# A change to a kernel

A Trainium2 kernel in raw Bass. Each change is traced through the code before it is run; then its result is given, and at the end why.

## The inputs

From the reference program:

~~~python
kernel_name = 'mk_conv_seq_d4_conv_nchw16_r4_045031'
~~~

The reference program's inputs, by name, type and shape:

~~~text
x: float32 [16, 16, 32, 32]
L0_conv_pn_g: float32 [1024]
L0_conv_pn_b: float32 [1024]
L0_conv_Wqk_p: float32 [1024, 2048]
L0_conv_Wv_p: float32 [1024, 1024]
L0_conv_conv_p_w: float32 [128, 1, 3, 3]
L0_conv_conv_p_b: float32 [128]
L0_conv_Wout_p: float32 [1024, 1024]
L0_conv_pln_g: float32 [1024]
L0_conv_pln_b: float32 [1024]
L0_conv_Wqk_w: float32 [1024, 2048]
L0_conv_wn_g: float32 [16384]
L0_conv_wn_b: float32 [16384]
L0_conv_Wv_w: float32 [16384, 1024]
L0_conv_conv_w_w: float32 [128, 1, 3, 3]
L0_conv_conv_w_b: float32 [128]
L0_conv_Wout_w: float32 [1024, 16384]
L1_conv_w1: float32 [16, 16, 3, 3]
L1_conv_b1: float32 [16]
L1_conv_w2: float32 [16, 16, 3, 3]
L1_conv_b2: float32 [16]
L2_conv_w1: float32 [16, 16, 3, 3]
L2_conv_b1: float32 [16]
L2_conv_w2: float32 [16, 16, 3, 3]
L2_conv_b2: float32 [16]
L3_conv_alpha_param: float32 []
L3_conv_beta_param: float32 []
~~~

## The kernel

This version passes the check below. Parts that the changes do not touch are left out, as marked.

~~~python
from contextlib import ExitStack
import concourse.bass as bass
from concourse import mybir
F32 = mybir.dt.float32
FR = mybir.dt.float32r
ALU = mybir.AluOpType
ACT = mybir.ActivationFunctionType
AX = mybir.AxisListType
P = 128
B, C, S = 16, 16, 32
HEADS = 8
PS = 8
PPW = S // PS
TOK = B * PPW * PPW
PD = PS * PS * C
WD = S * S * C
DH = PD // HEADS
KC = PD // P
TT = TOK // P
NBLK = TT * HEADS
BL = B // TT
G = 4
RG = S // G
WP = S + 2
ROWF = WP * B
ROW = S * B
NSLOT = 4
SLOTF = KC * 1024
PREFIX = ["q", "V0", "V1", "k", "V2", "V3", "V4", "v", "V5", "V6", "V7", "wq", "wk", "o"]
NV = WD // P // KC
NO = WD // 1024
V_FIRST = 8
STEPS = 10
NCH = 4
SLOTS = STEPS * NCH
LOOP_FROM = NCH + 3
LOOPS = (SLOTS + 1 - LOOP_FROM) // NCH
LOOP_END = LOOP_FROM + NCH * LOOPS
LN_EPS, D_EPS, DT = 1e-5, 1e-6, 0.01
NCONV = 4
WB = 8
WAVES = S // WB
QUAD = 32
def columns(w, layer):
    return (0 if w == 0 else WB * w - 1 - layer), (S if w == WAVES - 1 else WB * (w + 1) - 1 - layer)
def convs_after(s):
    if s == NO - 1:
        return [(WAVES - 1, layer) for layer in range(NCONV)]
    return [(w, s - G + 1 - G * w) for w in range(WAVES - 1) if 0 <= s - G + 1 - G * w < NCONV]
def halo_rows(eng, copy, shifts, w, layer, source, waits, halo_sem):
    a_, b_ = columns(w, layer)
    src, halo = source
    at = slice(a_ * B, b_ * B)
    cols = lambda part, g0, g1, dw: src[part, g0:g1, a_ + dw:b_ + dw, :].rearrange("p g w b -> p g (w b)")
    for semaphore, count in waits:
        eng.wait_ge(semaphore, count)
    for dw in shifts:
        copy(halo[dw * QUAD:(dw + 1) * QUAD, 1:G, at], cols(slice(P - QUAD, P), 0, G - 1, dw)).then_inc(halo_sem, 1)
    for n, dw in enumerate(shifts):
        eng.wait_ge(halo_sem, (w * NCONV + layer) * 2 * len(shifts) + n + 1)
        copy(halo[dw * QUAD:dw * QUAD + C, 0:G - 1, at], cols(slice(0, C), 1, G, dw)).then_inc(halo_sem, 1)
def pairs_done(w, layer, h):
    return (w * NCONV // 2 + layer // 2) * 2 + h + 1
PARAMS = [("pn_g", KC), ("pn_b", KC), ("pln_g", KC), ("pln_b", KC), ("wn_g", P), ("wn_b", P),
# ... lines 65 to 70 left out
NPARAM = _at
UX = ((1, "SV"), (-1, "-SV"))
UY = ((0, "2DV"), (1, "DV"), (-1, "DV"))
UXY = ((2, "DS"), (1, "2DS"), (-1, "-2DS"), (-2, "-DS"))
UYY = ((0, "6DD"), (1, "4DD"), (-1, "4DD"), (2, "DD"), (-2, "DD"))
UXX = ((0, "-2SS"), (2, "SS"), (-2, "SS"))
MATS = ["SV", "-SV", "DV", "2DV", "SS", "-2SS", "DS", "2DS", "-2DS", "-DS", "DD", "4DD", "6DD", "-2DD"]
PW = S + 4
PROW = PW * B
NVM = 2 * len(MATS) * P
def build(nc, x_patch, x_window, x_conv, params, wqk_p, wv_p, wout_p, wqk_w, wv_w, wout_w,
          conv_band, conv_halo, vmats, edge, y_rows, out):
    with ExitStack() as ctx:
        def sb(name, cols):
            return ctx.enter_context(nc.sbuf_tensor(name, [P, cols], F32))
        def sem(name):
            return ctx.enter_context(nc.semaphore(name))
        with ExitStack() as shared:
            vmr = shared.enter_context(nc.sbuf_tensor("vmr", [P, NVM], FR))
            u_parts = shared.enter_context(nc.sbuf_tensor("u_parts", [P, 2 * NCH * PROW], FR))
        ring = sb("ring", NSLOT * SLOTF)
# ... lines 92 to 102 left out
        small = sb("small", 896)
        bank = ctx.enter_context(nc.psum_tensor("bank", [P, 8, 512], F32))
        def par(name):
            a, b = COL[name]
            return prm[:, a:b]
        ident = par("ident")
        slot = [ring[:, r * SLOTF:(r + 1) * SLOTF].rearrange("p (k n) -> p k n", k=KC) for r in range(NSLOT)]
        fl = reg_a[:, :].rearrange("p (k t) -> p k t", k=KC)
        prob = reg_a[:, :].rearrange("p (i k) -> p i k", i=NBLK)
        sq = reg_b[:, :].rearrange("p (k t) -> p k t", k=KC)
        prob_t = reg_b[:, :].rearrange("p (i q) -> p i q", i=NBLK)
        q_t = reg_c[:, :].rearrange("p (h t) -> p h t", h=HEADS)
        rows = reg_c[:, :].rearrange("p (t e) -> p t e", t=TT)
# ... lines 116 to 121 left out
        xa4 = xa[:, :].rearrange("p (g w b) -> p g w b", g=G, b=B)
        xb4 = reg_d[:, :].rearrange("p (g w b) -> p g w b", g=G, b=B)
        at = [0]
        def sm(cols):
            at[0] += cols
            return small[:, at[0] - cols:at[0]]
# ... lines 128 to 133 left out
        logit, lmax, wexp, wwt, omd, fct, line, ds, nds = (sm(2) for _ in range(9))
# ... lines 135 to 137 left out
        wft = sm(KC * 2 * B)
        ld_patch, ld_prm, ld_win, ld_img = sem("ld_patch"), sem("ld_prm"), sem("ld_win"), sem("ld_img")
        ld_slot = [sem(f"ld_slot{r}") for r in range(NSLOT)]
        ld_band, ld_vm = sem("ld_band"), sem("ld_vm")
        pe = {n: sem("pe_" + n) for n in (
            "slot_used", "patch_mean", "patch_var", "win_mean", "pool", "win_var", "pl_mean", "pl_var", "qkv",
            "scores", "vt", "pt", "attn", "out", "ds", "conv", "fld1", "fld2", "edge")}
        ve = {n: sem("ve_" + n) for n in (
            "order", "consts", "patch_part", "patch_centred", "fl", "win_sums", "win_centred", "win_sq_sums", "xw", "pl_sums",
            "pl_sq_sums", "pln", "negmax", "prob", "pf", "dsl", "stage", "conv", "bank_turn", "img",
            "clip1", "clip2", "slope", "outer", "cross", "kh", "cliph", "diff", "clipd", "u", "pad", "fin", "u0", "halo")}
        ac = {n: sem("ac_" + n) for n in (
            "order", "patch_sq", "patch_std", "fl", "win_sq", "win_std", "pl_std", "qkv", "vt", "exp", "pt", "rows",
            "wwk", "wv", "conv", "evac1", "sqr", "lnw", "psq", "w15", "lnd", "inv", "beta", "x3", "hi", "halo")}
        po = {n: sem("po_" + n) for n in ("zero", "stat", "bandz", "vm", "padz", "lo", "cxy", "m", "absum", "hn", "nk")}
        st_rows, ld_u, st_out = sem("st_rows"), [sem(f"ld_u{x}") for x in range(NCH)], sem("st_out")
        block = ctx.enter_context(nc.Block())
        stat = reg_e
        STATF = KC * B + B
        stat_v = [reg_e[:, 1024 + m * STATF:1024 + (m + 1) * STATF] for m in range(4)]
        CB = (RG + 2) * C
        bands = reg_c[:, 0:3 * NCONV * CB].rearrange("p (m n) -> p m n", n=CB)
        hmats = xw[:, 0:2 * NCONV * P].rearrange("p (m n) -> p m n", n=P)
        halo_of = {0: reg_e[:, :].rearrange("p (g n) -> p g n", g=G), 1: reg_f[:, :].rearrange("p (g n) -> p g n", g=G)}
        def halo_source(layer):
            return (xa4, halo_of[0]) if layer % 2 == 0 else (xb4, halo_of[1])
        def halo_waits(w, layer):
            if layer == 0:
                return [(ve["stage"], G * (w + 1)), (po["zero"], 4)]
            before = ve if layer % 2 == 0 else ac
            return [(before["conv"], pairs_done(w, layer - 1, 1))]
        la = [NVM + 2 * NCH * PROW]
        def arena(cols):
            la[0] += cols
            return ring[:, la[0] - cols:la[0]]
        u = [reg_a[:, x * PROW:(x + 1) * PROW] for x in range(3)] + [reg_g[:, 0:PROW]]
        u3 = lambda c: u[c].rearrange("p (w b) -> p w b", b=B)
        x3 = arena(NCH * ROW).rearrange("p (x n) -> p x n", x=NCH)
        edge_m = arena(P)
        dual = lambda cols: [arena(cols) for _ in range(2)]
        u_hi = [u_parts[:, c * PROW:(c + 1) * PROW] for c in range(NCH)]
        u_lo = [u_parts[:, (NCH + c) * PROW:(NCH + c + 1) * PROW] for c in range(NCH)]
        u_in = lambda c: u3(c)[:, 2:S + 2, :]
        vm = ring[:, la[0]:la[0] + NVM]
        fld = dual(5 * ROW)
        sqs = dual(3 * ROW)
        cxy, mxy, slope = dual(ROW), dual(ROW), dual(ROW)
        ab, abs_ = dual(2 * ROW), dual(ROW)
        num = dual(2 * ROW)
        lnw = [arena(ROW)] * 2
        den, inv = dual(2 * ROW), dual(2 * ROW)
        kh = num
        hb, dif = ([reg_b[:, n * ROW:(n + 1) * ROW] for n in ns] for ns in ((0, 1), (2, 3)))
        assert la[0] <= NSLOT * SLOTF
        def result(x):
            return kh[x // 2][:, (x % 2) * ROW:(x % 2 + 1) * ROW]
        def mat(name, first):
            n = MATS.index(name) + (0 if first else len(MATS))
            return vmr[:, n * P:(n + 1) * P]
        def slot_ready(eng, k):
            eng.wait_ge(ld_slot[k % NSLOT], 16 * (k // NSLOT + 1))
        k0 = len(PREFIX)
        k1 = k0 + NV - V_FIRST
        U_PREFIX = V_FIRST + 2
        U_V = U_PREFIX + NV - V_FIRST
        U_ALL = U_V + NO
        released, n_v = [], 0
        for kind in PREFIX:
# ... lines 206 to 213 left out
        def _(sp):
            sp.dma_start(reg_a[:, :], x_patch).then_inc(ld_patch, 16)
            sp.dma_start(xw[:, 0:P * B], x_window).then_inc(ld_win, 16)
            vslot = 0
            for k, kind in enumerate(PREFIX + ["V"] * NSLOT):
                if k >= NSLOT:
                    sp.wait_ge(*released[k - NSLOT])
                if kind in ("q", "k"):
                    n0 = 0 if kind == "q" else PD
# ... lines 223 to 229 left out
                else:
                    src = wv_w[vslot].rearrange("p (k n) -> p k n", k=KC)
                    vslot += 1
                sp.dma_start(slot[k % NSLOT], src).then_inc(ld_slot[k % NSLOT], 16)
            with sp.Fori(1, (NV - V_FIRST) // NSLOT) as i:
                for m in range(NSLOT):
                    sp.wait_ge(pe["slot_used"], i * NSLOT + (U_PREFIX + m - NSLOT + 1))
                    r = (k0 + m) % NSLOT
                    sp.dma_start(ring[:, r * SLOTF:(r + 1) * SLOTF], wv_w[i * NSLOT + (V_FIRST + m)]).then_inc(ld_slot[r], 16)
            with sp.Fori(0, NO // NSLOT) as i:
                for m in range(NSLOT):
                    sp.wait_ge(pe["slot_used"], i * NSLOT + (U_V + m - NSLOT + 1))
                    r = (k1 + m) % NSLOT
                    sp.dma_start(ring[:, r * SLOTF:(r + 1) * SLOTF], wout_w[i * NSLOT + m]).then_inc(ld_slot[r], 16)
            for part, (w, done) in enumerate(((WAVES - 2, columns(WAVES - 2, NCONV - 1)[1]), (WAVES - 1, S))):
                a_ = 0 if part == 0 else columns(WAVES - 1, NCONV - 1)[0]
                for g in range(G):
                    sp.wait_ge(ve["conv"], pairs_done(w, NCONV - 1, g // 2))
                    sp.dma_start(y_rows[:, g * RG:(g + 1) * RG, a_ * B:done * B].rearrange("c r n -> r c n"),
                                 xa4[:, g, 1 + a_:1 + done, :].rearrange("p w b -> p (w b)")).then_inc(st_rows, 16)
                sp.wait_ge(st_rows, 16 * G * (part + 1))
                if part == 0:
                    sp.wait_ge(po["padz"], 2)
                for x in range(NCH):
                    sp.dma_start(u[x][:, (2 + a_) * B:(2 + done) * B],
                                 y_rows[x * 4:(x + 1) * 4, :, a_ * B:done * B].rearrange("c h n -> (c h) n")).then_inc(ld_u[x], 16)
                if part == 0:
                    sp.wait_ge(pe["slot_used"], U_ALL)
                    sp.dma_start(vm, vmats).then_inc(ld_vm, 16)
                    sp.dma_start(edge_m, edge).then_inc(ld_vm, 16)
            for x in range(NCH):
                sp.wait_ge(ve["fin"], x + 1)
                sp.dma_start(out[x * P:(x + 1) * P, :], result(x)).then_inc(st_out, 16)
            sp.wait_ge(st_out, 16 * NCH)
        @block.tensor
        def _(te):
            def used(ins):
                ins.then_inc(pe["slot_used"], 1)
            def all_sum(dst, src, ready, value, signal):
                te.wait_ge(ready, value)
                te.matmul(dst, ones[:, :], src, start=True, stop=True).then_inc(pe[signal], 1)
            def project_t(k, first, between=None):
                slot_ready(te, k)
                for h in range(HEADS):
# ... lines 274 to 280 left out
                            te.wait_ge(ac["fl"], c + 1)
                        ins = te.matmul(bank[:, 4 + n % 2, (h % 2) * TOK:(h % 2 + 1) * TOK],
                                        slot[k % NSLOT][:, c, h * DH:(h + 1) * DH], fl[:, c, :],
                                        start=(c == 0), stop=(c == KC - 1))
                    if h % 2 == 1:
                        ins.then_inc(pe["qkv"], 1)
            def thin(k, lhs, b_, n0, start, stop):
                for c in range(KC):
                    for j in range(4):
                        ins = te.matmul(bank[32 * j:32 * j + 32, b_, n0:n0 + 256], lhs(c),
                                        slot[k % NSLOT][:, c, 256 * j:256 * j + 256],
                                        start=start and c == 0, stop=stop and c == KC - 1, skip_group_check=True)
                return ins
            def v_slot(s):
                k = PREFIX.index(f"V{s}")
                slot_ready(te, k)
                used(thin(k, lambda c: xw[:, (s * KC + c) * B:(s * KC + c) * B + 2 * B], 7, 0, s == 0, False))
# ... lines 298 to 301 left out
            te.wait_ge(ve["win_sums"], 2)
            te.matmul(bank[:, 3, :], par("pool"), reg_g[:, 0:512], start=True, stop=True).then_inc(pe["pool"], 1)
            all_sum(bank[:, 1, 0:TOK], patch_part2, ve["patch_part"], 2, "patch_var")
            def window_sums():
                te.wait_ge(ve["patch_centred"], 1)
                all_sum(bank[:, 0, 0:B], wsq_sum, ve["win_sq_sums"], 1, "win_var")
                all_sum(bank[:, 1, 0:B], pl_sum, ve["pl_sums"], 1, "pl_mean")
# ... lines 309 to 368 left out
            for n in range(4):
# ... lines 370 to 372 left out
                for c in range(HEADS):
                    ins = te.matmul(bank[:, 4 + n % 2, :], pf_t[:, t * HEADS + c, :],
                                    slot[ko % NSLOT][:, c, half * 512:(half + 1) * 512], start=(c == 0), stop=(c == HEADS - 1))
                ins.then_inc(pe["out"], 1)
            te.wait_ge(ve["dsl"], 2)
            te.matmul(bank[:, 3, 0:64], reg_b[:, 0:P], ident.rearrange("p (g b) -> p g b", g=G)[:, :, 0:B],
                      start=True, stop=True).then_inc(pe["ds"], 1)
            with te.Fori(0, (NV - V_FIRST) // NSLOT) as i:
                for m in range(NSLOT):
                    te.wait_ge(ld_slot[(k0 + m) % NSLOT], i * 16 + 16 * ((k0 + m) // NSLOT + 1))
                    te.wait_ge(po["stat"], i * NSLOT + (m + 1))
                    used(thin(k0 + m, lambda c: stat_v[m][:, c * B:(c + 2) * B], 7, 0, False, False))
            def conv(w, layer):
                a_, b_ = columns(w, layer)
                src, halo = halo_source(layer)
                out_ = lambda g: bank[:, g, 0:(b_ - a_) * B]
                for g in range(G):
                    if layer % 2:
                        te.wait_ge(ac["conv"], pairs_done(w, layer - 1, g // 2))
                    elif layer:
                        te.wait_ge(ve["conv"], pairs_done(w, layer - 1, g // 2))
                    elif w:
                        te.wait_ge(ve["conv"], pairs_done(w - 1, NCONV - 1, g // 2))
                    for dw in range(3):
                        te.matmul(out_(g), bands[:, layer * 3 + dw, C:C + P],
                                  src[:, g, a_ + dw:b_ + dw, :], start=(dw == 0), stop=False)
                te.wait_ge(ac["halo"], 2 * (w * NCONV + layer + 1))
                te.wait_ge(ve["halo"], 4 * (w * NCONV + layer + 1))
                for g in range(G):
                    te.matmul(out_(g), hmats[0:6 * C, layer + (NCONV if g == G - 1 else 0), :], halo[0:6 * C, g, a_ * B:b_ * B],
                              start=False, stop=True).then_inc(pe["conv"], 1)
            for s_ in range(NO):
                i, m = s_ // NSLOT, s_ % NSLOT
                te.wait_ge(ld_slot[(k1 + m) % NSLOT], 16 * i + 16 * ((k1 + m) // NSLOT + 1))
                te.wait_ge(ve["bank_turn"], s_ + 1)
                used(thin(k1 + m, lambda c: wft[:, c * 2 * B:(c + 1) * 2 * B], 4 + m, 0, True, True))
                for w, layer in convs_after(s_):
                    if layer == 0:
                        te.wait_ge(ve["stage"], G * (w + 1))
                    if (w, layer) == (0, 0):
                        te.wait_ge(ld_band, 16 * (RG + 9))
                    conv(w, layer)
            def stencil(dst, c, first, terms, ends):
                last = None
                for part in (u_hi[c], u_lo[c]):
                    p3 = part.rearrange("p (w b) -> p w b", b=B)
                    for n, (off, m) in enumerate(terms):
                        last = te.matmul(dst, mat(m, first), p3[:, 2 + off:2 + off + S, :],
                                         start=(part is u_hi[c] and n == 0),
                                         stop=(part is u_lo[c] and n == len(terms) - 1 and not ends))
                    if ends:
                        last = te.matmul(dst.rearrange("p (w b) -> p w b", b=B)[:, 0:S:S - 1, :], mat(ends, first),
                                         p3[:, 2:S + 2:S - 1, :], start=False, stop=part is u_lo[c])
                return last
            def fields(k, c, first, wait):
                b1 = 5 * (c % 2)
                te.wait_ge(po["lo"], k + 1)
                if wait:
                    te.wait_ge(ac["evac1"], k - 1)
                stencil(bank[:, b1, :], c, first, UX, None)
                stencil(bank[:, b1 + 1, :], c, first, UY, None)
                stencil(bank[:, b1 + 2, :], c, first, UXY, None).then_inc(pe["fld1"], 1)
                if wait or c:
                    te.wait_ge(ve["clip2"], k)
                stencil(bank[:, 3, :], c, first, UYY, "-2DD")
                stencil(bank[:, 4, :], c, first, UXX, None).then_inc(pe["fld2"], 1)
            te.wait_ge(po["vm"], 1)
            te.wait_ge(ld_vm, 32)
            te.wait_ge(ve["conv"], pairs_done(WAVES - 1, NCONV - 1, 1))
            for k in range(4):
                fields(k, k, True, k >= 2)
            with te.Fori(1, STEPS) as i:
                for c in range(NCH):
                    fields(i * NCH + c, c, False, True)
            te.wait_ge(ve["clip2"], SLOTS)
            for x in range(NCH):
                te.wait_ge(ve["pad"], SLOTS - NCH + x + 1)
                te.matmul(bank[:, x, :], edge_m, u_in(x), start=True, stop=True).then_inc(pe["edge"], 1)
        @block.vector
        def _(v):
            n_order = [0]
            def then(ins):
                n_order[0] += 1
                ins.then_inc(ve["order"], 1)
                v.wait_ge(ve["order"], n_order[0])
            def kb(row, k):
                return row.unsqueeze(1).to_broadcast([P, k, row.shape[1]])
# ... lines 460 to 609 left out
            v.tensor_tensor(wft, t1, t2, ALU.add).then_inc(ve["bank_turn"], NSLOT)
            def conv(w, layer):
                a_, b_ = columns(w, layer)
                for h in range(2):
                    v.wait_ge(pe["conv"], (w * NCONV + layer) * G + 2 * h + 2)
                    xv = xa4[:, 2 * h:2 * h + 2, 1 + a_:1 + b_, :]
                    v.scalar_tensor_tensor(
                        xv, bank[:, 2 * h:2 * h + 2, 0:(b_ - a_) * B].rearrange("p g (w b) -> p g w b", b=B),
                        par("conv_b")[:, layer:layer + 1], xv, ALU.add, ALU.add).then_inc(ve["conv"], 1)
# ... lines 619 to 628 left out
                    halo_rows(v, v.tensor_copy, (1, 2), w, layer, halo_source(layer), halo_waits(w, layer), ve["halo"])
                    if layer % 2:
                        conv(w, layer)
            def f(par_, n, m=1):
                return fld[par_][:, n * ROW:(n + m) * ROW]
            def both_ends(c, col, step, apart):
                at = u3(c)[:, col:col + 1, :]
                return bass.AP(at.tensor, at.offset, [at.ap[0], [apart * B, 2], [step * B, 2], [1, B]])
            def slot_step(k, q, c, new, old, end, first=False):
                n = 1 - q
                if new:
                    v.wait_ge(ac["evac1"], k)
                    v.tensor_scalar(f(n, 0, 3), f(n, 0, 3), 10.0, -10.0, ALU.min, ALU.max).then_inc(ve["clip1"], 1)
                if end:
                    v.wait_ge(ac["beta"], k - 2)
                    v.scalar_tensor_tensor(dif[n], kh[n][:, 0:ROW], par("alpha"), hb[n],
                                           ALU.mult, ALU.add).then_inc(ve["diff"], 1)
                if new:
                    v.wait_ge(pe["fld2"], k)
                    v.tensor_scalar(f(n, 3, 2), bank[:, 3:5, :].rearrange("p x n -> p (x n)"), 10.0, -10.0,
                                    ALU.min, ALU.max).then_inc(ve["clip2"], 1)
                if end:
                    v.wait_ge(ve["diff"], k - 2)
                    v.tensor_scalar(dif[n], dif[n], 1.0, -1.0, ALU.min, ALU.max).then_inc(ve["clipd"], 1)
                if new:
                    v.wait_ge(ac["sqr"], k)
                    v.scalar_tensor_tensor(slope[n], sqs[n][:, 0:ROW], 1.0, sqs[n][:, ROW:2 * ROW],
                                           ALU.add, ALU.add).then_inc(ve["slope"], 1)
                if end:
                    v.wait_ge(ve["clipd"], k - 2)
                    if first:
                        v.wait_ge(ac["x3"], k - 2)
                    v.scalar_tensor_tensor(u_in(c), dif[n].rearrange("p (w b) -> p w b", b=B), DT, u_in(c),
                                           ALU.mult, ALU.add).then_inc(ve["u"], 1)
                if old:
                    v.wait_ge(po["nk"], k - 1)
                    v.wait_ge(po["hn"], k - 1)
                    v.wait_ge(ac["inv"], k - 1)
                    v.tensor_tensor(kh[q], num[q], inv[q], ALU.mult).then_inc(ve["kh"], 1)
                if end:
                    v.wait_ge(ve["u"], k - 2)
                    v.tensor_copy(both_ends(c, 0, 2, PW - 3), both_ends(c, 3, 0, S - 3)).then_inc(ve["pad"], 1)
                if new:
                    v.wait_ge(ve["clip2"], k)
                    v.scalar_tensor_tensor(ab[n], sqs[n][:, 0:2 * ROW], 1.0, f(n, 3, 2),
                                           ALU.add, ALU.mult).then_inc(ve["outer"], 1)
                if old:
                    v.wait_ge(ve["kh"], k - 1)
                    v.tensor_scalar(kh[q], kh[q], 5.0, -5.0, ALU.min, ALU.max).then_inc(ve["cliph"], 1)
                if new:
                    v.wait_ge(po["cxy"], k)
                    v.scalar_tensor_tensor(cxy[n], cxy[n], -2.0, f(n, 2), ALU.mult, ALU.mult).then_inc(ve["cross"], 1)
            for n in ("alpha", "beta"):
                then(v.scalar_tensor_tensor(par(n), par(n), -1.0, par(n), ALU.mult, ALU.max))
            for x in range(NCH):
                v.wait_ge(ld_u[x], 32)
                v.tensor_copy(u3(x)[:, 0:PW:PW - 1, :], u3(x)[:, 2:S + 2:S - 1, :]).then_inc(ve["u0"], 1)
            for k in range(1, LOOP_FROM):
                slot_step(k, k % 2, (k - 3) % NCH, True, k > 1, k > 2, True)
            with v.Fori(1, LOOPS + 1) as i:
                for m in range(NCH):
                    slot_step(i * NCH + (m + 3), (m + 3) % 2, m, True, True, True)
            for k in range(LOOP_END, SLOTS + 3):
                slot_step(k, k % 2, (k - 3) % NCH, k <= SLOTS, k <= SLOTS + 1, True)
            for x in range(NCH):
                v.wait_ge(pe["edge"], x + 1)
                v.wait_ge(ac["x3"], x + 1)
                if x == 0:
                    v.wait_ge(ve["diff"], SLOTS)
                v.scalar_tensor_tensor(result(x), bank[:, x, :], 0.7, x3[:, x, :], ALU.mult, ALU.add).then_inc(ve["fin"], 1)
        @block.scalar
        def _(a):
# ... lines 701 to 708 left out
            for c in range(KC):
                a.wait_ge(ve["fl"], c + 1)
                a.activation(fl[:, c, :], fl[:, c, :], ACT.Identity, bias=par("pn_b")[:, c:c + 1]).then_inc(ac["fl"], 1)
            a.wait_ge(ve["win_centred"], 1)
            a.activation(reg_g[:, :], xw[:, 0:P * B], ACT.Square).then_inc(ac["win_sq"], 1)
# ... lines 714 to 726 left out
            for n in range(4):
                a.wait_ge(pe["qkv"], 8 + n + 1)
                a.activation(reg_e[:, n * 512:(n + 1) * 512], bank[:, 4 + n % 2, :], ACT.Copy).then_inc(ac["qkv"], 1)
            for n in range(4):
                a.wait_ge(pe["vt"], n + 1)
                a.activation(reg_f[:, n * 512:(n + 1) * 512], bank[:, 4 + n % 2, :], ACT.Copy).then_inc(ac["vt"], 1)
            a.wait_ge(ve["negmax"], 1)
            for i in range(NBLK):
                a.activation(prob[:, i, :], prob[:, i, :], ACT.Exp, bias=negmax[:, i:i + 1],
                             accum_out=psum_exp[:, i:i + 1]).then_inc(ac["exp"], 1)
            for n in range(4):
                a.wait_ge(pe["pt"], n + 1)
                a.activation(reg_b[:, n * 512:(n + 1) * 512], bank[:, 4 + n % 2, :], ACT.Copy).then_inc(ac["pt"], 1)
            a.wait_ge(pe["slot_used"], U_PREFIX)
            a.activation(reg_b[:, 0:256], bank[:, 6, 256:512], ACT.Copy).then_inc(ac["wwk"], 1)
            a.wait_ge(ve["dsl"], 1)
            a.activation(wexp, logit, ACT.Exp).then_inc(ac["wwk"], 1)
            for n in range(4):
                a.wait_ge(pe["out"], n + 1)
                a.activation(reg_c[:, n * 512:(n + 1) * 512], bank[:, 4 + n % 2, :], ACT.Copy).then_inc(ac["rows"], 1)
            a.wait_ge(pe["slot_used"], U_V)
            a.wait_ge(ve["img"], TT)
            a.activation(reg_b[:, 0:256], bank[:, 7, 0:256], ACT.Copy).then_inc(ac["wv"], 1)
            nc.scalar.preload_act_table_set("natural_log_exp_and_others")
            for w, layer in [c for s_ in range(NO) for c in convs_after(s_)]:
                a_, b_ = columns(w, layer)
                halo_rows(a, lambda o, i: a.activation(o, i, ACT.Copy), (0,), w, layer, halo_source(layer),
                          halo_waits(w, layer), ac["halo"])
                if layer % 2:
                    continue
                for h in range(2):
                    a.wait_ge(pe["conv"], (w * NCONV + layer) * G + 2 * h + 2)
                    a.activation(xb4[:, 2 * h:2 * h + 2, 1 + a_:1 + b_, :],
                                 bank[:, 2 * h:2 * h + 2, 0:(b_ - a_) * B].rearrange("p g (w b) -> p g w b", b=B),
                                 ACT.Relu, bias=par("conv_b")[:, layer:layer + 1]).then_inc(ac["conv"], 1)
            def high(k, c, later):
                if not later:
                    a.wait_ge(ve["u0"], c + 1)
                else:
                    a.wait_ge(ve["pad"], k - (NCH - 1))
                    a.wait_ge(pe["fld2"], k - (NCH - 1))
                a.activation(u_hi[c], u[c], ACT.Copy).then_inc(ac["hi"], 1)
            def evac1(k, n):
                a.wait_ge(pe["fld1"], k)
                a.activation(fld[n][:, 0:3 * ROW], bank[:, 5 * n:5 * n + 3, :].rearrange("p x n -> p (x n)"),
                             ACT.Copy).then_inc(ac["evac1"], 1)
            def slot_step(k, q, new, old, c, ahead):
                n = 1 - q
                if old:
                    a.wait_ge(ac["psq"], k - 1)
                    a.wait_ge(ac["w15"], k - 1)
                    a.activation(den[q], den[q], ACT.Ln, bias=d_eps).then_inc(ac["lnd"], 1)
                if new:
                    a.wait_ge(ve["clip1"], k)
                    a.activation(sqs[n], fld[n][:, 0:3 * ROW], ACT.Square).then_inc(ac["sqr"], 1)
                if old:
                    a.wait_ge(ac["lnd"], k - 1)
                    a.activation(inv[q], den[q], ACT.Exp, scale=-1.0).then_inc(ac["inv"], 1)
                if new:
                    a.wait_ge(ve["slope"], k)
                    a.activation(lnw[n], slope[n], ACT.Ln, bias=d_eps).then_inc(ac["lnw"], 1)
                    a.activation(den[n][:, 0:ROW], slope[n], ACT.Square).then_inc(ac["psq"], 1)
                    a.wait_ge(ac["lnw"], k)
                    a.activation(den[n][:, ROW:2 * ROW], lnw[n], ACT.Exp, bias=ln2, scale=1.5).then_inc(ac["w15"], 1)
                if c is not None:
                    high(k + 1, c, k + 1 >= NCH)
                if ahead:
                    evac1(k + 1, q)
                if old:
                    a.wait_ge(ve["cliph"], k - 1)
                    a.activation(hb[q], kh[q][:, ROW:2 * ROW], ACT.Copy, scale=par("beta")).then_inc(ac["beta"], 1)
            high(0, 0, False)
            high(1, 1, False)
            for x in range(NCH):
                a.wait_ge(ld_u[x], 32)
                a.activation(x3[:, x, :], u_in(x).rearrange("p w b -> p (w b)"), ACT.Copy, scale=0.3).then_inc(ac["x3"], 1)
            evac1(1, 0)
            for k in range(1, LOOP_FROM):
                slot_step(k, k % 2, True, k > 1, (k + 1) % NCH, True)
            with a.Fori(1, LOOPS + 1) as i:
                for m in range(NCH):
# ... lines 808 to 811 left out
        def _(p):
            p.memset(xa[:, :], 0.0).then_inc(po["zero"], 1)
            p.wait_ge(pe["scores"], 4)
            p.memset(reg_d[:, :], 0.0).then_inc(po["zero"], 1)
            p.wait_ge(pe["attn"], 4)
            p.wait_ge(ve["xw"], 1)
            for m in range(NSLOT):
                n = V_FIRST + m
                p.tensor_copy(stat_v[m], xw[:, n * KC * B:n * KC * B + STATF]).then_inc(po["stat"], 1)
            with p.Fori(1, (NV - V_FIRST) // NSLOT) as i:
                for m in range(NSLOT):
                    p.wait_ge(pe["slot_used"], i * NSLOT + (U_PREFIX + m - NSLOT + 1))
                    p.tensor_copy(stat_v[m], xw[:, bass.ds(i * (NSLOT * KC * B) + (V_FIRST + m) * KC * B, STATF)])\
                        .then_inc(po["stat"], 1)
            p.wait_ge(ve["img"], TT)
            p.memset(bands, 0.0).then_inc(po["bandz"], 1)
            p.wait_ge(po["bandz"], 1)
            for r in range(RG):
                p.dma_start(bands[r * C:(r + 1) * C, :, r * C:(r + 3) * C],
                            conv_band.rearrange("c (m n) -> c m n", n=3 * C)).then_inc(ld_band, 16)
            p.wait_ge(pe["slot_used"], U_V)
            p.memset(hmats, 0.0).then_inc(po["bandz"], 1)
            p.wait_ge(po["bandz"], 2)
            halo_src = conv_halo.rearrange("c (s m n) -> c s m n", s=2, n=C)
            for dw in range(3):
                q0, shift = dw * QUAD, slice(dw * C, (dw + 1) * C)
                p.dma_start(hmats[q0 + C:q0 + 2 * C, 0:NCONV, 0:C], halo_src[shift, 0]).then_inc(ld_band, 16)
                p.dma_start(hmats[q0 + C:q0 + 2 * C, NCONV:, 0:C], halo_src[shift, 0]).then_inc(ld_band, 16)
                p.dma_start(hmats[q0:q0 + C, 0:NCONV, P - C:P], halo_src[shift, 1]).then_inc(ld_band, 16)
            p.memset(reg_e[:, :], 0.0).then_inc(po["zero"], 1)
            p.wait_ge(ve["pf"], 4)
            p.memset(reg_f[:, :], 0.0).then_inc(po["zero"], 1)
            p.memset(reg_a[:, :], 0.0).then_inc(po["padz"], 1)
            p.memset(reg_g[:, :], 0.0).then_inc(po["padz"], 1)
            p.wait_ge(ld_vm, 32)
            p.tensor_copy(vmr[:, :], vm).then_inc(po["vm"], 1)
            def low(k, c):
                p.wait_ge(ac["hi"], k + 1)
                p.tensor_tensor(u_lo[c], u[c],
                                u_hi[c].bitcast(F32), ALU.subtract).then_inc(po["lo"], 1)
            def slot_step(k, q, c):
                p.wait_ge(ve["clip1"], k)
                p.tensor_tensor(cxy[q], fld[q][:, 0:ROW], fld[q][:, ROW:2 * ROW], ALU.mult).then_inc(po["cxy"], 1)
                p.wait_ge(ve["clip2"], k)
                p.tensor_tensor(mxy[q], fld[q][:, 3 * ROW:4 * ROW], fld[q][:, 4 * ROW:5 * ROW], ALU.mult).then_inc(po["m"], 1)
                p.wait_ge(po["m"], k)
                p.wait_ge(ac["sqr"], k)
                p.tensor_tensor(num[q][:, 0:ROW], mxy[q], sqs[q][:, 2 * ROW:3 * ROW], ALU.subtract).then_inc(po["nk"], 1)
                p.wait_ge(ve["outer"], k)
                p.tensor_tensor(abs_[q], ab[q][:, 0:ROW], ab[q][:, ROW:2 * ROW], ALU.add).then_inc(po["absum"], 1)
                if c is not None:
                    low(k + 1, c)
                p.wait_ge(ve["cross"], k)
                p.wait_ge(po["absum"], k)
                p.tensor_tensor(num[q][:, ROW:2 * ROW], abs_[q], cxy[q], ALU.add).then_inc(po["hn"], 1)
            low(0, 0)
            low(1, 1)
# ... lines 869 to 876 left out
def vertical_operators(np):
    sv = np.eye(S) * 2 + np.eye(S, k=1) + np.eye(S, k=-1)
    dv = np.eye(S, k=1) - np.eye(S, k=-1)
    edge = np.eye(S)
    edge[0], edge[S - 1] = edge[1], edge[S - 2]
    ops = {"SV": sv / 8, "DV": dv / 8, "SS": sv @ sv / 64, "DS": dv @ sv / 64, "DD": dv @ dv / 64}
    def op(name):
        factor = name[:-2]
        return {"": 1, "-": -1}.get(factor) or int(factor), ops[name[-2:]]
    four = lambda m: np.kron(np.eye(P // S), m.T)
    mats = [four(op(n)[0] * op(n)[1]) for n in MATS] + [four(op(n)[0] * op(n)[1] @ edge) for n in MATS]
    return (np.concatenate(mats, 1).astype(np.float32), four(edge).astype(np.float32))
def kernel(**inputs):
    import numpy as np
    import concourse.bacc as bacc
    from concourse.bass_utils import run_bass_kernel_spmd
    a = {k: np.asarray(v) for k, v in inputs.items()}
    x = a["x"]
    d = {}
    x8 = x.reshape(TT, BL, C, PPW, PS, PPW, PS)
    d["x_patch"] = x8.transpose(4, 6, 2, 0, 5, 3, 1).reshape(P, KC * TOK)
    d["x_window"] = x.transpose(2, 3, 1, 0).reshape(P, P * B)
    d["x_conv"] = x.reshape(B, C, G, RG, S).transpose(3, 1, 2, 4, 0).reshape(P, G * ROW)
    L0 = {k[len("L0_conv_"):]: v for k, v in a.items() if k.startswith("L0_conv_")}
    d["wqk_p"], d["wv_p"], d["wout_p"] = L0["Wqk_p"], L0["Wv_p"], L0["Wout_p"]
    d["wqk_w"] = L0["Wqk_w"].reshape(32, 4, KC, 2, PD).transpose(3, 1, 0, 2, 4).reshape(2, P, SLOTF)
    d["wv_w"] = L0["Wv_w"].reshape(P, NV, SLOTF).transpose(1, 0, 2)
    d["wout_w"] = L0["Wout_w"].reshape(4, KC, 32, G, 4, 2, 4, 8, C).transpose(6, 3, 0, 2, 1, 4, 7, 5, 8)\
        .reshape(NO, P, SLOTF)
    by_quadrant = lambda t: np.broadcast_to(t.reshape(1, 4, 32).transpose(0, 2, 1)[:, :, None, :], (4, 32, 2, 4)).reshape(P, KC)
    conv_w = np.stack([a[f"L{l}_conv_w{i}"] for l in (1, 2) for i in (1, 2)])
    conv_b = np.stack([a[f"L{l}_conv_b{i}"] for l in (1, 2) for i in (1, 2)])
    d["conv_band"] = conv_w[:, :, :, ::-1, :].transpose(2, 0, 4, 3, 1).reshape(C, 3 * NCONV * 3 * C)
    d["conv_halo"] = conv_w[:, :, :, 0::2, :].transpose(4, 2, 3, 0, 1).reshape(3 * C, 2 * NCONV * C)
    tok = np.arange(P)
    rows = tok // 4
    pooled_at = np.arange(P) % 32
    cols = {
        "pn_g": L0["pn_g"].reshape(P, KC), "pn_b": L0["pn_b"].reshape(P, KC),
        "pln_g": L0["pln_g"].reshape(32, 4, KC).transpose(1, 0, 2).reshape(P, KC),
        "pln_b": L0["pln_b"].reshape(32, 4, KC).transpose(1, 0, 2).reshape(P, KC),
        "wn_g": L0["wn_g"].reshape(P, P), "wn_b": L0["wn_b"].reshape(P, P),
        "cp_w": L0["conv_p_w"].reshape(DH, 9), "cp_b": L0["conv_p_b"].reshape(DH, 1),
        "cw_w": by_quadrant(L0["conv_w_w"][:, 0, 1, 1]), "cw_b": by_quadrant(L0["conv_w_b"]),
        "conv_b": np.tile(conv_b.T, (RG, 1)),
        "alpha": np.broadcast_to(a["L3_conv_alpha_param"].reshape(1, 1), (P, 1)),
        "beta": np.broadcast_to(a["L3_conv_beta_param"].reshape(1, 1), (P, 1)),
        "ident": np.eye(P, dtype=np.float32),
        "mask": np.where(tok[:, None] % BL == tok[None] % BL, 0.0, -1e30).astype(np.float32),
        "pool": (((rows // 4)[:, None] * 4 + (tok % 4)[:, None]) == pooled_at[None]).astype(np.float32) / 16,
    }
    d["params"] = np.concatenate([cols[n] for n, _ in PARAMS], 1)
    d["vmats"], d["edge"] = vertical_operators(np)
    nc = bacc.Bacc("TRN2", target_bir_lowering=False, num_devices=1)
    arrays, args = {}, []
    for n in ("x_patch", "x_window", "x_conv", "params", "wqk_p", "wv_p", "wout_p", "wqk_w", "wv_w", "wout_w",
              "conv_band", "conv_halo", "vmats", "edge"):
        arrays[n] = np.ascontiguousarray(d[n])
        assert arrays[n].dtype == np.float32, n
        args.append(nc.dram_tensor(n, arrays[n].shape, F32, kind="ExternalInput").ap())
    args.append(nc.dram_tensor("y_rows", (C, S, ROW), F32, kind="Internal").ap())
    args.append(nc.dram_tensor("out", (NCH * P, ROW), F32, kind="ExternalOutput").ap())
    build(nc, *args)
    r = run_bass_kernel_spmd(nc, [arrays], core_ids=[0])
    return r.results[0]["out"].reshape(C, S, S, B).transpose(3, 0, 1, 2)
~~~

## The check

Each version is built for the chip and then run in the instruction-level simulator with its race detector on. The run must end, and the outputs must be finite and agree with the reference within bounds. A version can fail by a data race, a semaphore race, a deadlock, NaN or inf, wrong values, a read of memory that it has not written, or a refusal by the build. The simulator fills memory that was never written with NaN and refuses most reads of bytes that still belong to an earlier tile. The race detector takes semaphore waits and drains, with what follows from them, as order. Queue order serves between TensorE's matmuls and transposes, except in the row-tile case below; on another engine it does not order a compute instruction's write after an earlier compute instruction's read, whatever the distance. It also counts as data races, when nothing orders them, two engines on one PSUM bank and 32-partition quadrant, reads included; two matmuls from different row tiles of one tiling mode into one bank and quadrant; and two Pool instructions in which different Q7 cores both read or both write the same 16 partitions, the cores being counted from each operand's start partition. A wait on an engine's compute instruction covers its earlier compute instructions. Most reads of SBUF or PSUM bytes last written under another tensor's name are refused, padding included.

## Change 1, to the kernel above

~~~diff
--- before.py
+++ after.py
@@ -32,6 +32,8 @@
 V_FIRST = 8
 STEPS = 10
 NCH = 4
+CC = C // NCH
+HALF = ROW // 2
 SLOTS = STEPS * NCH
 LOOP_FROM = NCH + 3
 LOOPS = (SLOTS + 1 - LOOP_FROM) // NCH
@@ -40,6 +42,7 @@
 NCONV = 4
 WB = 8
 WAVES = S // WB
+NPIECE = 4
 QUAD = 32
 def columns(w, layer):
     return (0 if w == 0 else WB * w - 1 - layer), (S if w == WAVES - 1 else WB * (w + 1) - 1 - layer)
@@ -79,7 +82,7 @@
 PROW = PW * B
 NVM = 2 * len(MATS) * P
 def build(nc, x_patch, x_window, x_conv, params, wqk_p, wv_p, wout_p, wqk_w, wv_w, wout_w,
-          conv_band, conv_halo, vmats, edge, y_rows, out):
+          conv_band, conv_halo, vmats, edge, out):
     with ExitStack() as ctx:
         def sb(name, cols):
             return ctx.enter_context(nc.sbuf_tensor(name, [P, cols], F32))
@@ -141,16 +144,16 @@
         ld_band, ld_vm = sem("ld_band"), sem("ld_vm")
         pe = {n: sem("pe_" + n) for n in (
             "slot_used", "patch_mean", "patch_var", "win_mean", "pool", "win_var", "pl_mean", "pl_var", "qkv",
-            "scores", "vt", "pt", "attn", "out", "ds", "conv", "fld1", "fld2", "edge")}
+            "scores", "vt", "pt", "attn", "out", "ds", "conv", "fld1", "fld2", "edge", "chunk")}
         ve = {n: sem("ve_" + n) for n in (
             "order", "consts", "patch_part", "patch_centred", "fl", "win_sums", "win_centred", "win_sq_sums", "xw", "pl_sums",
             "pl_sq_sums", "pln", "negmax", "prob", "pf", "dsl", "stage", "conv", "bank_turn", "img",
-            "clip1", "clip2", "slope", "outer", "cross", "kh", "cliph", "diff", "clipd", "u", "pad", "fin", "u0", "halo")}
+            "clip1", "clip2", "slope", "outer", "cross", "kh", "cliph", "diff", "clipd", "u", "pad", "fin", "u0", "halo", "u_in")}
         ac = {n: sem("ac_" + n) for n in (
             "order", "patch_sq", "patch_std", "fl", "win_sq", "win_std", "pl_std", "qkv", "vt", "exp", "pt", "rows",
-            "wwk", "wv", "conv", "evac1", "sqr", "lnw", "psq", "w15", "lnd", "inv", "beta", "x3", "hi", "halo")}
+            "wwk", "wv", "conv", "evac1", "sqr", "lnw", "psq", "w15", "lnd", "inv", "beta", "x3", "hi", "halo", "u_in")}
         po = {n: sem("po_" + n) for n in ("zero", "stat", "bandz", "vm", "padz", "lo", "cxy", "m", "absum", "hn", "nk")}
-        st_rows, ld_u, st_out = sem("st_rows"), [sem(f"ld_u{x}") for x in range(NCH)], sem("st_out")
+        ld_last, st_out = [sem(f"ld_last{n}") for n in range(NPIECE)], sem("st_out")
         block = ctx.enter_context(nc.Block())
         stat = reg_e
         STATF = KC * B + B
@@ -178,6 +181,7 @@
         u_hi = [u_parts[:, c * PROW:(c + 1) * PROW] for c in range(NCH)]
         u_lo = [u_parts[:, (NCH + c) * PROW:(NCH + c + 1) * PROW] for c in range(NCH)]
         u_in = lambda c: u3(c)[:, 2:S + 2, :]
+        u_half = lambda c, half: u[c][:, 2 * B + half * HALF:2 * B + (half + 1) * HALF]
         vm = ring[:, la[0]:la[0] + NVM]
         fld = dual(5 * ROW)
         sqs = dual(3 * ROW)
@@ -236,27 +240,22 @@
                     sp.wait_ge(pe["slot_used"], i * NSLOT + (U_PREFIX + m - NSLOT + 1))
                     r = (k0 + m) % NSLOT
                     sp.dma_start(ring[:, r * SLOTF:(r + 1) * SLOTF], wv_w[i * NSLOT + (V_FIRST + m)]).then_inc(ld_slot[r], 16)
-            with sp.Fori(0, NO // NSLOT) as i:
+            with sp.Fori(0, NO // NSLOT - 1) as i:
                 for m in range(NSLOT):
                     sp.wait_ge(pe["slot_used"], i * NSLOT + (U_V + m - NSLOT + 1))
                     r = (k1 + m) % NSLOT
                     sp.dma_start(ring[:, r * SLOTF:(r + 1) * SLOTF], wout_w[i * NSLOT + m]).then_inc(ld_slot[r], 16)
-            for part, (w, done) in enumerate(((WAVES - 2, columns(WAVES - 2, NCONV - 1)[1]), (WAVES - 1, S))):
-                a_ = 0 if part == 0 else columns(WAVES - 1, NCONV - 1)[0]
-                for g in range(G):
-                    sp.wait_ge(ve["conv"], pairs_done(w, NCONV - 1, g // 2))
-                    sp.dma_start(y_rows[:, g * RG:(g + 1) * RG, a_ * B:done * B].rearrange("c r n -> r c n"),
-                                 xa4[:, g, 1 + a_:1 + done, :].rearrange("p w b -> p (w b)")).then_inc(st_rows, 16)
-                sp.wait_ge(st_rows, 16 * G * (part + 1))
-                if part == 0:
-                    sp.wait_ge(po["padz"], 2)
-                for x in range(NCH):
-                    sp.dma_start(u[x][:, (2 + a_) * B:(2 + done) * B],
-                                 y_rows[x * 4:(x + 1) * 4, :, a_ * B:done * B].rearrange("c h n -> (c h) n")).then_inc(ld_u[x], 16)
-                if part == 0:
-                    sp.wait_ge(pe["slot_used"], U_ALL)
-                    sp.dma_start(vm, vmats).then_inc(ld_vm, 16)
-                    sp.dma_start(edge_m, edge).then_inc(ld_vm, 16)
+            for s_ in range(NO - NSLOT, NO):
+                sp.wait_ge(pe["slot_used"], U_V + s_ - NSLOT + 1)
+                r = (k1 + s_) % NSLOT
+                if s_ < NO - 1:
+                    sp.dma_start(ring[:, r * SLOTF:(r + 1) * SLOTF], wout_w[s_]).then_inc(ld_slot[r], 16)
+            for n in range(NPIECE):
+                sp.dma_start(ring[:, r * SLOTF + n * SLOTF // NPIECE:r * SLOTF + (n + 1) * SLOTF // NPIECE],
+                             wout_w[NO - 1, :, n * SLOTF // NPIECE:(n + 1) * SLOTF // NPIECE]).then_inc(ld_last[n], 16)
+            sp.wait_ge(pe["slot_used"], U_ALL)
+            sp.dma_start(vm, vmats).then_inc(ld_vm, 16)
+            sp.dma_start(edge_m, edge).then_inc(ld_vm, 16)
             for x in range(NCH):
                 sp.wait_ge(ve["fin"], x + 1)
                 sp.dma_start(out[x * P:(x + 1) * P, :], result(x)).then_inc(st_out, 16)
@@ -284,8 +283,10 @@
                                         start=(c == 0), stop=(c == KC - 1))
                     if h % 2 == 1:
                         ins.then_inc(pe["qkv"], 1)
-            def thin(k, lhs, b_, n0, start, stop):
+            def thin(k, lhs, b_, n0, start, stop, pieces=False):
                 for c in range(KC):
+                    if pieces and c % (KC // NPIECE) == 0:
+                        te.wait_ge(ld_last[c // (KC // NPIECE)], 16)
                     for j in range(4):
                         ins = te.matmul(bank[32 * j:32 * j + 32, b_, n0:n0 + 256], lhs(c),
                                         slot[k % NSLOT][:, c, 256 * j:256 * j + 256],
@@ -401,17 +402,37 @@
                 for g in range(G):
                     te.matmul(out_(g), hmats[0:6 * C, layer + (NCONV if g == G - 1 else 0), :], halo[0:6 * C, g, a_ * B:b_ * B],
                               start=False, stop=True).then_inc(pe["conv"], 1)
+            def chunk_rows(x, g, half):
+                w0 = half * S // 2
+                return te.matmul(bank[QUAD * g:QUAD * (g + 1), 4 + x, (1 - half) * HALF:(2 - half) * HALF],
+                                 ident.rearrange("p (r c) -> p r c", c=C)[:, :, x * CC:(x + 1) * CC],
+                                 xa4[:, g, 1 + w0:1 + w0 + S // 2, :], start=True, stop=True, skip_group_check=True)
             for s_ in range(NO):
                 i, m = s_ // NSLOT, s_ % NSLOT
-                te.wait_ge(ld_slot[(k1 + m) % NSLOT], 16 * i + 16 * ((k1 + m) // NSLOT + 1))
+                if s_ < NO - 1:
+                    te.wait_ge(ld_slot[(k1 + m) % NSLOT], 16 * i + 16 * ((k1 + m) // NSLOT + 1))
                 te.wait_ge(ve["bank_turn"], s_ + 1)
-                used(thin(k1 + m, lambda c: wft[:, c * 2 * B:(c + 1) * 2 * B], 4 + m, 0, True, True))
+                used(thin(k1 + m, lambda c: wft[:, c * 2 * B:(c + 1) * 2 * B], 4 + m, 0, True, True, s_ == NO - 1))
+                if s_ == NO - 1:
+                    te.wait_ge(ve["conv"], pairs_done(WAVES - 2, NCONV - 1, 1))
+                    for x in range(NCH):
+                        for g in range(G):
+                            ins = chunk_rows(x, g, 0)
+                        ins.then_inc(pe["chunk"], 1)
                 for w, layer in convs_after(s_):
                     if layer == 0:
                         te.wait_ge(ve["stage"], G * (w + 1))
                     if (w, layer) == (0, 0):
                         te.wait_ge(ld_band, 16 * (RG + 9))
                     conv(w, layer)
+            te.wait_ge(ve["stage"], NO)
+            for h in range(2):
+                te.wait_ge(ve["conv"], pairs_done(WAVES - 1, NCONV - 1, h))
+                for x in range(NCH):
+                    for g in (2 * h, 2 * h + 1):
+                        ins = chunk_rows(x, g, 1)
+                    if h:
+                        ins.then_inc(pe["chunk"], 1)
             def stencil(dst, c, first, terms, ends):
                 last = None
                 for part in (u_hi[c], u_lo[c]):
@@ -426,6 +447,9 @@
                 return last
             def fields(k, c, first, wait):
                 b1 = 5 * (c % 2)
+                if k == 0:
+                    te.wait_ge(ac["u_in"], NCH + 2)
+                    te.wait_ge(ve["u_in"], 2)
                 te.wait_ge(po["lo"], k + 1)
                 if wait:
                     te.wait_ge(ac["evac1"], k - 1)
@@ -438,7 +462,6 @@
                 stencil(bank[:, 4, :], c, first, UXX, None).then_inc(pe["fld2"], 1)
             te.wait_ge(po["vm"], 1)
             te.wait_ge(ld_vm, 32)
-            te.wait_ge(ve["conv"], pairs_done(WAVES - 1, NCONV - 1, 1))
             for k in range(4):
                 fields(k, k, True, k >= 2)
             with te.Fori(1, STEPS) as i:
@@ -681,7 +704,11 @@
             for n in ("alpha", "beta"):
                 then(v.scalar_tensor_tensor(par(n), par(n), -1.0, par(n), ALU.mult, ALU.max))
             for x in range(NCH):
-                v.wait_ge(ld_u[x], 32)
+                if x % 2 == 0:
+                    v.wait_ge(pe["chunk"], NCH + x + 2)
+                    v.tensor_copy(u_half(x + 1, 1), bank[:, 5 + x, 0:HALF]).then_inc(ve["u_in"], 1)
+                v.wait_ge(ac["u_in"], NCH + x // 2 + 1)
+                v.wait_ge(ve["u_in"], x // 2 + 1)
                 v.tensor_copy(u3(x)[:, 0:PW:PW - 1, :], u3(x)[:, 2:S + 2:S - 1, :]).then_inc(ve["u0"], 1)
             for k in range(1, LOOP_FROM):
                 slot_step(k, k % 2, (k - 3) % NCH, True, k > 1, k > 2, True)
@@ -752,6 +779,11 @@
                 a_, b_ = columns(w, layer)
                 halo_rows(a, lambda o, i: a.activation(o, i, ACT.Copy), (0,), w, layer, halo_source(layer),
                           halo_waits(w, layer), ac["halo"])
+                if (w, layer) == (WAVES - 1, 0):
+                    a.wait_ge(po["padz"], 2)
+                    for x in range(NCH):
+                        a.wait_ge(pe["chunk"], x + 1)
+                        a.activation(u_half(x, 0), bank[:, 4 + x, HALF:2 * HALF], ACT.Copy).then_inc(ac["u_in"], 1)
                 if layer % 2:
                     continue
                 for h in range(2):
@@ -795,10 +827,13 @@
                 if old:
                     a.wait_ge(ve["cliph"], k - 1)
                     a.activation(hb[q], kh[q][:, ROW:2 * ROW], ACT.Copy, scale=par("beta")).then_inc(ac["beta"], 1)
+            for x in (0, 2):
+                a.wait_ge(pe["chunk"], NCH + x + 1)
+                a.activation(u_half(x, 1), bank[:, 4 + x, 0:HALF], ACT.Copy).then_inc(ac["u_in"], 1)
             high(0, 0, False)
             high(1, 1, False)
             for x in range(NCH):
-                a.wait_ge(ld_u[x], 32)
+                a.wait_ge(ve["u0"], x + 1)
                 a.activation(x3[:, x, :], u_in(x).rearrange("p w b -> p (w b)"), ACT.Copy, scale=0.3).then_inc(ac["x3"], 1)
             evac1(1, 0)
             for k in range(1, LOOP_FROM):
@@ -883,7 +918,7 @@
     def op(name):
         factor = name[:-2]
         return {"": 1, "-": -1}.get(factor) or int(factor), ops[name[-2:]]
-    four = lambda m: np.kron(np.eye(P // S), m.T)
+    four = lambda m: np.kron(m.T, np.eye(CC))
     mats = [four(op(n)[0] * op(n)[1]) for n in MATS] + [four(op(n)[0] * op(n)[1] @ edge) for n in MATS]
     return (np.concatenate(mats, 1).astype(np.float32), four(edge).astype(np.float32))
 def kernel(**inputs):
@@ -934,8 +969,8 @@
         arrays[n] = np.ascontiguousarray(d[n])
         assert arrays[n].dtype == np.float32, n
         args.append(nc.dram_tensor(n, arrays[n].shape, F32, kind="ExternalInput").ap())
-    args.append(nc.dram_tensor("y_rows", (C, S, ROW), F32, kind="Internal").ap())
     args.append(nc.dram_tensor("out", (NCH * P, ROW), F32, kind="ExternalOutput").ap())
     build(nc, *args)
     r = run_bass_kernel_spmd(nc, [arrays], core_ids=[0])
-    return r.results[0]["out"].reshape(C, S, S, B).transpose(3, 0, 1, 2)
+    y = r.results[0]["out"].reshape(NCH, G, RG, CC, S, B)
+    return y.transpose(5, 0, 3, 1, 2, 4).reshape(B, C, S, S)
~~~

### Trace

1. Hunks in order.
- Constants `CC`=4, `HALF`=256, `NPIECE`=4.
- `y_rows` argument dropped.
- Semaphores `chunk`, two `u_in`, `ld_last[0..3]` added; `st_rows`, `ld_u` removed.
- `u_half` views of u[0..3] (reg_a, reg_g).
- SP: last four wout slots unrolled, slot 15 in four pieces; y_rows round trip removed; vmats and edge loads kept.
- `thin`: `pieces` waits.
- PE: `chunk_rows` into banks 4..7, after thin 15 and after the convs.
- `fields`: waits at k=0; the conv wait before it removed.
- DVE: copies from banks 5 and 7 before u0.
- ACT: copies from banks 4..7 (upper halves) at (3,0), later from banks 4 and 6; x3 waits `u0`.
- Host: `four` reordered, output transpose changed, y_rows tensor dropped.

2. Constants: NO=16, NV=16, KC=8, SLOTF=8192, k1=22, U_V=18, U_ALL=34. The SP loop now covers i=0..2, slots 0..11. The unrolled s_=12 waits 18+12-4+1=27; the loop form gave 3*4+18+0-3=27. For s_=15, r=(22+15)%4=1, and PE uses slot[(22+3)%4]=slot[1]. The two agree.

3. Does piece n hold the right k-chunks? Piece n is 2048 columns, which is c=2n and 2n+1. `thin` waits `ld_last[c // 2]` at c=0,2,4,6. Each semaphore has one DMA and reaches 16. The `ld_slot` wait is skipped only for s_=15, whose DMA no longer increments it. Closed by `if c % (KC // NPIECE) == 0`-style waits ahead of each pair.

4. Data layout. x_conv has partition r*16+c. The stationary operand picks columns r*16+4x+c', shape [128,8,4], so M=32; out partition 32g+4r+c' holds row 8g+r, channel 4x+c'. That is row*4+c', matching `np.kron(m.T, np.eye(CC))`. The output reshape (NCH,G,RG,CC,S,B) transposed (5,0,3,1,2,4) gives B, channel, row, column. Values agree. The stationary operand has two free dims; the Trainium skill describes engine operands as a start address with step/count pairs after dim 0 and includes TensorE's stationary operand, so the hardware form exists. Whether the builder wants it flat is not shown.

5. Are xa columns final when half 0 is read? Half 0 reads image columns 0..15. The wait is `pairs_done(2, 3, 1)`: (4+1)*2+2=12. Wave 2 layer 3 ends at column 24-1-3=20, so 0..15 are done, and wave 3 writes from column 20 on. Closed.

6. Bank use of half 0. `chunk_rows(x, g, 0)` writes bank 4+x, columns 256..511, quadrant g; all four quadrants of banks 4..7 are written. `thin` for s_=12..15 writes banks 4..7, columns 0..255, all quadrants. Those results must be evacuated by another engine. GpSimd cannot read PSUM, and ACT's conv loop, printed whole, has no read of banks 4..7 except the new one. So the evacuation is DVE's staging in the partly unprinted lines, signalled by `stage` and `bank_turn`. Is the PE write of bank 7 ordered after DVE's read of thin 15's result?

7. PE's order at s_=15: thin 15 into bank 7, `used` (slot_used=34), wait `ve["conv"]` ≥ 12, then chunks x=0..3, the last into bank 7. The only DVE event waited for is conv count 12, the second half of DVE's conv (2,3). `convs_after(14)` contains (2,3): 14-4+1-8=3. `convs_after(15)` is wave 3.

8. Could DVE's read of thin 15 come before conv (2,3) in an unprinted order? PE issues conv (2,3) before thin 15, and that conv waits `ve["halo"]` ≥ 4*(11+1)=48, which DVE supplies in `halo_rows` for (2,3). A DVE wait for thin 15 ahead of that halo would therefore lock, and the printed `halo_rows(...)` is followed directly by `if layer % 2: conv(w, layer)`. So DVE's read of bank 7 for s_=15 comes after the increment that makes conv 12. The wait of step 7 does not cover it.

9. Does another chain cover it? `te.wait_ge(ve["stage"], NO)` stands only after the loop, ahead of half 1. `bank_turn` ≥ 16 is four initial turns plus the turns through s_=11 (initial `NSLOT`), so it concerns thin 11. Nothing between thin 15 and `chunk_rows(3, g, 0)` waits for staging 15. The columns are disjoint (0..255 against 256..511), but the Trainium skill's PSUM rule is per bank and quadrant: a TensorE write against a VectorE read collides even at disjoint columns. This is an unordered PE write and DVE read on bank 7 in all four quadrants. Banks 4..6 are covered, since stagings 12..14 precede conv (2,3) on DVE: layer 0 of wave 2 needs stage 12, and the released slots come in order; 13 and 14 are likely so but their lines are left out.

10. Remaining places. ACT's half-0 reads (banks 4..7) stand before ACT's conv (3,0); PE reaches half 1 only after DVE conv (3,3), which follows PE conv (3,1) and its wait on `ac["conv"]`. Ordered. Half 1 also waits `stage` 16. Within half 1, `start=True` clears bits only; finished data stays, and ACT and DVE read after chunk counts.

11. Chunk counts: half 0 gives 1..4, half 1 gives 5..8 at h=1. ACT waits 4+0+1=5 and 4+2+1=7 for banks 4 and 6; DVE waits 6 and 8 for banks 5 and 7 (`5 + x`). While DVE waits 6 and reads bank 5, PE may still write banks 6 and 7, which are different banks. `ac["u_in"]` ends at 6, `ve["u_in"]` at 2. u0 for x=0,1 waits 5 and 1; for x=2,3 waits 6 and 2: both halves of each u are covered.

12. u memory: reg_a and reg_g are zeroed by Pool; ACT waits `padz` ≥ 2 before its first u write, and DVE's u writes follow through PE's conv (3,3). x3 sits in slot 1; ACT writes it after chunk, hence after thin 15. `fields` at k=0 waits `u_in` 6 and 2, which follow every read of banks 4..7, and DVE's conv reads of banks 0..3. In the loop `k == 0` compares a loop expression; whether that is plain false is the builder's affair, and extra waits there would be harmless.

13. Weighing. The piece loads, layout, counts and hand-over waits hold. The fault met first is bank 7: `chunk_rows(3, g, 0)` after thin 15, with the DVE staging read of s_=15 ordered by nothing before it. By step 8 this holds on every schedule. A build refusal over the two-dim stationary operand or the symbolic comparison is only possible. The forecast is a data race in the form of a PSUM bank conflict.

Verdict before the run: it fails with a data race (chance of passing: 9 in 100).

### Result

The version was refused by the build.

~~~text
AssertionError: matmul: the stationary operand (lhsT) lowers to [[704, 128], [16, 8], [1, 4]], which must be a [K, M] pattern with exactly one free dimension (got 3 dims including the partition dim); slice or rearrange lhsT so its free dims merge (the compiler back end: "RHS AP can only have one free dimension")
  line 973, in kernel: build(nc, *args)
  line 263, in build: @block.tensor
  line 420, in _: ins = chunk_rows(x, g, 0)
  line 407, in chunk_rows: return te.matmul(bank[QUAD * g:QUAD * (g + 1), 4 + x, (1 - half) * HALF:(2 - half) * HALF],
~~~

## Trying a fix

The message says that `chunk_rows(x, g, 0)` hands `te.matmul` a stationary operand lowered to [[704, 128], [16, 8], [1, 4]]. After the partition dim, 8 rows at step 16 and 4 channels at step 1 cannot merge, while one free dim is required. The line `ident.rearrange("p (r c) -> p r c", c=C)[:, :, x * CC:(x + 1) * CC]` sets it off. A repair needs 32 evenly spaced columns. Columns x, x+4, ... hold channels 4c'+x and still give out partition 32g+4r+c', so the operators stand and only the host's channel order changes; a permuted identity would need space and a copy. Step 9's missing order on bank 7 is hidden behind this: `ve["stage"]` at `NO` can be waited for before `chunk_rows(3, g, 0)`.

~~~diff
--- before.py
+++ after.py
@@ -406,5 +406,5 @@
                 w0 = half * S // 2
                 return te.matmul(bank[QUAD * g:QUAD * (g + 1), 4 + x, (1 - half) * HALF:(2 - half) * HALF],
-                                 ident.rearrange("p (r c) -> p r c", c=C)[:, :, x * CC:(x + 1) * CC],
+                                 ident[:, x:P:NCH],
                                  xa4[:, g, 1 + w0:1 + w0 + S // 2, :], start=True, stop=True, skip_group_check=True)
             for s_ in range(NO):
@@ -416,4 +416,5 @@
                 if s_ == NO - 1:
                     te.wait_ge(ve["conv"], pairs_done(WAVES - 2, NCONV - 1, 1))
+                    te.wait_ge(ve["stage"], NO)
                     for x in range(NCH):
                         for g in range(G):
@@ -974,3 +975,3 @@
     r = run_bass_kernel_spmd(nc, [arrays], core_ids=[0])
     y = r.results[0]["out"].reshape(NCH, G, RG, CC, S, B)
-    return y.transpose(5, 0, 3, 1, 2, 4).reshape(B, C, S, S)
+    return y.transpose(5, 3, 0, 1, 2, 4).reshape(B, C, S, S)
~~~

The slice has one free dim, [4, 32], and the host's transpose puts channel 4c'+x back in place. The stage wait orders the chunk writes after staging 15; it should not lock, since conv (3, 0) needs the same count of 16 and thin 15 is already issued. The risks left are the comparison `k == 0` on a loop expression and the likely shape of the left-out staging lines. Neither outweighs the closed faults. Chance of passing: 77 in 100.

The patched version was refused by the build.

~~~text
ValueError: Cannot take boolean of RuntimeValue at compile time! Try & or | instead
  line 974, in kernel: build(nc, *args)
  line 263, in build: @block.tensor
  line 470, in _: fields(i * NCH + c, c, False, True)
  line 451, in fields: if k == 0:
~~~

### A second try, on top of the first

The run shows that the first fault is gone: the build now gets past both uses of `chunk_rows` to line 470, so the flat stationary operand is accepted. The stage wait is not yet tested by a run. Another fault shows, which the first one hid. The message says that a RuntimeValue was asked for its boolean at compile time, at `if k == 0:` in `fields`. Change 1 added that line. The four calls from `range(4)` pass plain integers, but `with te.Fori(1, STEPS) as i` passes `i * NCH + c`, and Python's `if` cannot decide on it. A repair can pick the first call from compile-time values: `first` is True only in the four unrolled calls, and there `c` equals `k`. No other printed line that change 1 adds tests a loop value.

~~~diff
--- before.py
+++ after.py
@@ -449,5 +449,5 @@
             def fields(k, c, first, wait):
                 b1 = 5 * (c % 2)
-                if k == 0:
+                if first and c == 0:
                     te.wait_ge(ac["u_in"], NCH + 2)
                     te.wait_ge(ve["u_in"], 2)
~~~

`first` and `c` are plain Python values in every call, so the build passes this line, and the waits for `ac["u_in"]` 6 and `ve["u_in"]` 2 stand ahead of the first stencil only. The simulator now sees the whole order for the first time: bank 7 after staging 15, both halves of each u, the x3 copy in slot 1. Those counts close on the printed lines; what remains is a race through left-out lines. Chance of passing: 80 in 100.

The patched version passed the check.

The run confirms that the build accepts `if first and c == 0:` and the flat slice, and that the whole order passes in the simulator; it was not run on a chip. The patch cures both refusals and keeps the whole change. The `ve["stage"]` wait, which no run tested alone, rests on left-out staging lines and holds all four half-0 chunks.

## Why change 1 failed

Two build rules decide the case, and both come from the messages: a stationary operand has exactly one free dimension, and a Python `if` cannot test a value that exists only at run time. Before the change, the image went through `y_rows` by DMA, without a selecting matmul, and the printed `ds` matmul sliced the identity as its moving operand. `fields` branched only on `wait` and `c`, and `mat` on the `first` passed down to it, all plain Python values; `fields` used `k` only in wait counts.

On a chip. The build refuses this version, so no program exists and nothing reaches a chip.

The trace in hindsight. Step 4 was the first miss. It found the "two free dims" on the stationary operand, reasoned from the general step/count form that "the hardware form exists", and left the builder's demand open. Step 12 was the second: it saw that `k == 0` compares a loop expression, but weighed only whether the extra waits would be harmless, not whether Python's `if` could decide at all. Step 13 then ranked refusal as "only possible", though a build refusal comes before any race. The printed code gave a hint: the printed stationary operands whose shape can be read, such as `ones[:, :]`, `hmats[...]` and `reg_b[:, 0:P]`, have one free dimension.

The race on bank 7 in steps 7 to 9 was never run. The patched version waits for `ve["stage"]` at `NO` before the first chunk, so a pass does not tell whether the gap was real. The staging lines are left out, and the DVE read of bank 7 is itself inferred. Step 9 also cites stage 12 for staging 12: with one count per staging, `ve["stage"]` ≥ 12 covers slots 0 to 11 only, so its cover of bank 4 was not shown either. In the patched version the one wait stands ahead of every x.

To carry over. When a matmul's stationary operand becomes a rearranged slice, write out its step/count pairs and check that the free dims merge into one; a form accepted for the moving operand does not carry over. When a helper is called both unrolled and from a `Fori`, check that no `if` in it has to take the boolean of a RuntimeValue at compile time.
